# A change to a kernel

A Trainium2 kernel in raw Bass. Each change is traced through the code before it is run; then its result is given, and at the end why.

## The inputs

The reference program's inputs, by name, type and shape:

~~~text
L0_attn_x: float32 [8, 512, 128]
L0_attn_w_qkv: float32 [128, 384]
L0_attn_w_out: float32 [128, 128]
L0_attn_b_out: float32 [128]
L0_ffn_w_gate: float32 [352, 128]
L0_ffn_w_up: float32 [352, 128]
L0_ffn_w_down: float32 [128, 352]
L1_attn_Wq: float32 [128, 128]
L1_attn_bq: float32 [128]
L1_attn_Wk: float32 [128, 128]
L1_attn_bk: float32 [128]
L1_attn_Wv: float32 [128, 128]
L1_attn_bv: float32 [128]
L1_attn_Wo: float32 [128, 128]
L1_attn_bo: float32 [128]
L1_ffn_Wr1: float32 [128, 32]
L1_ffn_br1: float32 [32]
L1_ffn_Wr2: float32 [32, 8]
L1_ffn_br2: float32 [8]
L1_ffn_Ws1: float32 [128, 512]
L1_ffn_bs1: float32 [512]
L1_ffn_Ws2: float32 [512, 128]
L1_ffn_bs2: float32 [128]
L1_ffn_We1: float32 [8, 128, 512]
L1_ffn_be1: float32 [8, 512]
L1_ffn_We2: float32 [8, 512, 128]
L1_ffn_be2: float32 [8, 128]
~~~

## The kernel

This version passes the check below. Parts that the changes do not touch are left out, as marked.

~~~python
import concourse.bass as bass
from concourse import mybir
from concourse.alu_op_type import AluOpType as ALU
from contextlib import ExitStack
FP32 = mybir.dt.float32
BF16 = mybir.dt.bfloat16
I32 = mybir.dt.int32
U32 = mybir.dt.uint32
ACT = mybir.ActivationFunctionType
AX = mybir.AxisListType
P = 128
B, T = 8, 512
NT = T // P
# ... lines 14 to 22 left out
E, FE = 8, 512
EC = FE // P
EPS = 1e-5
SCALE = 1.0 / float(HD) ** 0.5
SLOTS = 16
NEX = 2
NMX = 3
# ... lines 30 to 36 stand in the diff
NW = 4
LAST = B - 1
# ... lines 39 to 48 left out
def phase(l, b):
    if l == 0:
        return max(0, 2 * b - 1)
    return 2 * b + 2 if b < LAST else 2 * B - 1
class Banks:
# ... lines 54 to 58 left out
        return self.at(name)
    def at(self, name):
# ... lines 61 to 67 stand in the diff
            return ctx.enter_context(nc.sbuf_tensor(name, shape, dt))
        def sem(name):
            return ctx.enter_context(nc.semaphore(name))
        ident = sb("ident", [P, P])
# ... lines 72 to 81 left out
        w2_sb = sb("w2_sb", [P, EC, P])
        b2_sb = sb("b2_sb", [E + 1, P])
# ... lines 84 to 95 stand in the diff
        veps = [sb("veps0", [P, NT]), sb("veps1", [P, NT])]
        rstd = [sb("rstd0", [P, NT]), sb("rstd1", [P, NT])]
        qk_f = sb("qk_f", [P, 2, T])
        parts = sb("parts", [P, NP, 2, T], BF16)
        vs = [sb("vs0", [P, NT, NH, 2 * VW]), sb("vs1", [P, NT, NH, 2 * VW])]
        qs = [sb("qs0", [P, NH, T], BF16), sb("qs1", [P, NH, T], BF16)]
        ks = [sb("ks0", [P, NH, T], BF16), sb("ks1", [P, NH, T], BF16)]
        qm = [sb("qm0", [P, NH // 4, T], BF16), sb("qm1", [P, NH // 4, T], BF16)]
        km = [sb("km0", [P, NH // 4, T], BF16), sb("km1", [P, NH // 4, T], BF16)]
        nm = [sb("nm0", [P, NT, NH]), sb("nm1", [P, NT, NH])]
        nm_hl = sb("nm_hl", [NH // 2, 2, 2, T], BF16)
        ex = sb("ex", [P, NEX, HG, T])
# ... lines 108 to 121 left out
        hs = sb("hs", [P, EC, T])
        r1_sb = sb("r1_sb", [32, T])
        lg, lsort, le = sb("lg", [P, NT, E]), sb("lsort", [P, NT, E]), sb("le", [P, NT, E])
        lidx, lidxf = sb("lidx", [P, NT, E], U32), sb("lidxf", [P, NT, E])
        gsum, gpair, e2 = sb("gsum", [P, NT]), sb("gpair", [P, NT, 2]), sb("e2", [P, NT])
        tg = sb("tg", [P, B, 2, NT])
        oh = sb("oh", [P, B, 2, NT, E])
# ... lines 129 to 131 left out
        w9T = sb("w9T", [E + 1, T])
        count = sb("count", [P, E])
        place, picked = sb("place", [P, NT, E]), sb("picked", [P, 2, NT, E])
        pos = sb("pos", [P, B, 2, NT])
        pos_i = sb("pos_i", [P, B, 2, NT], I32)
# ... lines 137 to 154 stand in the diff
        acc = ctx.enter_context(nc.psum_tensor("sums", [P, 512], FP32))
        mx = [ctx.enter_context(nc.psum_tensor(f"mx{i}", [P, 2, 512], FP32)) for i in range(NMX)]
        ring, pairs, row_sets = Banks(1), Banks(NMX), Banks(1)
        ring_full, ring_free = sem("ring_full"), sem("ring_free")
        acc_free = sem("acc_free")
        mx_full = [sem(f"mx_full{i}") for i in range(NMX)]
        mx_free = [sem(f"mx_free{i}") for i in range(NMX)]
        weights_in, fp4_in, qkv0_in = sem("weights_in"), sem("fp4_in"), sem("qkv0_in")
        consts_set, vec_set = sem("consts_set"), sem("vec_set")
        fp4_done, ones_set = sem("fp4_done"), sem("ones_set")
        x_in = sem("x_in")
        var_ready = [sem("var_ready0"), sem("var_ready1")]
        rstd_ready = [sem("rstd_ready0"), sem("rstd_ready1")]
        xn_ready = [sem("xn_ready0"), sem("xn_ready1")]
        acc0_ready, macc_ready = sem("acc0_ready"), sem("macc_ready")
        qk_split, p3_ready = sem("qk_split"), sem("p3_ready")
        early_out, late_out = sem("early_out"), sem("late_out")
        max_in = [[sem(f"max_in{l}_{g}") for g in range(4)] for l in range(2)]
        stack_in = [[sem(f"stack_in{l}_{h}") for h in range(2)] for l in range(2)]
        rows_in = [[sem(f"rows_in{l}_{h}") for h in range(2)] for l in range(2)]
        pv_done = sem("pv_done")
        xq_ready, h_ready = sem("xq_ready"), sem("h_ready")
        rounded = sem("rounded")
        xq_scaled, h_scaled, high_ready = sem("xq_scaled"), sem("h_scaled"), sem("high_ready")
# ... lines 179 to 185 stand in the diff
        yb_in, fb_in, result_out = [sem("yb_in0"), sem("yb_in1")], [sem("fb_in0"), sem("fb_in1")], sem("result_out")
        summed = sem("summed")
# ... lines 188 to 190 left out
        def wait(eng, s, value):
            if value > 0:
                eng.wait_ge(s, value)
        def ring_read(eng, name):
            eng.wait_ge(ring_free, ring.at(name)[1] + 1)
# ... lines 196 to 206 left out
        def _(pe):
            def to_ring(name):
                _, before = ring.take(name)
                wait(pe, ring_free, before)
                return ring_bank
            def transpose_tiles(name, src, cols=P):
                bank = to_ring(name)
                for t in range(NT):
                    done = pe.transpose(bank[0:cols, t * P:(t + 1) * P], src(t), ident[:, :])
                done.then_inc(ring_full, 1)
            def product(name, lhsT, rhs, rows=P, width=T):
                bank = to_ring(name)
                pe.matmul(bank[0:rows, 0:width], lhsT, rhs, start=True, stop=True).then_inc(ring_full, 1)
            def token_product(name, src, w, width=P):
# ... lines 221 to 223 left out
                done.then_inc(ring_full, 1)
            def to_pair(name):
                p, before = pairs.take(name)
                wait(pe, mx_free[p], before)
# ... lines 228 to 260 left out
            def ffn_down(b):
# ... lines 262 to 267 left out
                done.then_inc(ring_full, 1)
# ... lines 269 to 310 left out
            def sums_transposed(l, b, t):
# ... lines 312 to 314 left out
                for i in range(4):
                    done = pe.transpose(bank[:, i * P:(i + 1) * P], pv_sb[:, i % 2, (t + i // 2) * P:(t + i // 2 + 1) * P], ident[:, :])
                done.then_inc(ring_full, 1)
            def attention_transposed(l, b):
                ring_read(pe, ("oT", l, b, 2))
                transpose_tiles(("aT", l, b), lambda t: att[:, t, :])
            def attention_out(l, b):
                ring_read(pe, ("aT", l, b))
# ... lines 323 to 329 stand in the diff
            def k1(b):
                product(("k1", b), wk1_sb[:, :], xnT[1][:, :])
# ... lines 332 to 335 left out
            def router_logits(b):
                ring_read(pe, ("r1", b))
# ... lines 338 to 344 left out
            def ranks(b):
# ... lines 346 to 352 left out
                done.then_inc(ring_full, 1)
# ... lines 354 to 356 left out
            def shared_out(b):
                ring_read(pe, ("wT", b))
                pair_read(pe, ("H", b, 1))
                bank = to_ring(("o", b))
                for t in range(NT):
                    for c in range(EC):
                        pe.matmul(bank[:, t * P:(t + 1) * P], hs[:, c, t * P:(t + 1) * P], w2_sb[:, c, :], start=c == 0, stop=False)
# ... lines 364 to 373 stand in the diff
                ring_read(pe, ("T", i))
                bank, full = to_pair(("TH", i))
                for c in range(EC):
                    done = pe.matmul(bank[:, c // 2, c % 2 * TS:(c % 2 + 1) * TS], wbuf[i % NW][:, c * P:(c + 1) * P], xgT[i % 2],
                                     start=True, stop=True)
                done.then_inc(full, 1)
            def tile_out(i):
                pair_read(pe, ("TH", i))
                bank = to_ring(("TO", i))
# ... lines 383 to 386 left out
                done.then_inc(ring_full, 1)
# ... lines 388 to 478 left out
            def turn_a(b):
                for k in range(SLOTS):
# ... lines 481 to 488 left out
                    if b >= 1:
                        maxima(1, b - 1, k)
# ... lines 491 to 498 stand in the diff
                        score_pair(1, b - 1, k, 0)
                    else:
# ... lines 501 to 510 left out
            def tile_step(i):
                if i == 0:
                    tile_in(0)
                if i + 1 < NTILE:
                    tile_in(i + 1)
                if i < NTILE:
                    tile_hidden(i)
                if i >= 1:
                    tile_out(i - 1)
# ... lines 520 to 525 left out
            pe.wait_ge(vec_set, 1)
            for n, (name, a) in enumerate((("wg", 0), ("wu", 3))):
# ... lines 528 to 531 left out
                done.then_inc(ring_full, 1)
# ... lines 533 to 536 left out
            done.then_inc(ring_full, 1)
            quantized_x(0)
            for u in range(SLOTS):
                if u == 2:
                    ring_read(pe, "wd")
# ... lines 542 to 550 left out
            pe.wait_ge(weights_in, 16 * N_WEIGHT_DMAS)
            for b in range(B):
# ... lines 553 to 560 stand in the diff
                score_pair(1, LAST, k, 0)
# ... lines 562 to 570 left out
        def _(act):
            def from_ring(name):
                act.wait_ge(ring_full, ring.at(name)[1] + 1)
# ... lines 574 to 581 left out
            def values0(b):
                bank = from_ring(("v0", b))
                wait(act, pv_done, slot_of(0, b - 1, SLOTS) if b else 0)
                act.copy(vs[0][:, :, :, VW:VW + HD].rearrange("p t h d -> p (t h) d"),
                         bank[:, :].rearrange("p (n d) -> p n d", d=HD)).then_inc(ring_free, 1)
            def qk_out(l, b, m):
                wait(act, p3_ready, phase(l, b))
# ... lines 589 to 596 left out
            def shared_hidden(b, i):
                bank, free = from_pair(("H", b, i))
                if b == 0:
                    act.wait_ge(zero_out, 16 * NZERO)
                c = 2 * i
                act.activation(hs[:, c, :], bank[:, 0, :], ACT.Silu, bias=b1_sb[:, c:c + 1])
                act.activation(hs[:, c + 1, :], bank[:, 1, :], ACT.Silu, bias=b1_sb[:, c + 1:c + 2]).then_inc(free, 1)
            def exponentials(l, b, k, i):
                s = slot_of(l, b, k)
                if i == 0:
                    wait(act, pv_done, s - NEX + 1)
# ... lines 608 to 612 left out
            def max_rows(l, b, half):
                layer, batches = rows_before(l, b)
                wait(act, rows_in[layer][half], batches * N_ROWS)
# ... lines 616 to 622 left out
                act.activation(le[:, :, :], le[:, :, :], ACT.Exp).then_inc(le_ready, 1)
# ... lines 624 to 629 stand in the diff
                    done = act.activation(hm[i % 2][:, c, :], bank[:, c // 2, c % 2 * TS:(c % 2 + 1) * TS], ACT.Silu,
                                          bias=wbuf[i % NW][:, FE + EC * P + c:FE + EC * P + c + 1])
                done.then_inc(free, 1)
# ... lines 633 to 709 left out
            def turn_a(b):
                for k in range(SLOTS):
                    if b <= LAST:
                        exponentials(0, b, k, 0)
                    work_a(b, k, "a")
# ... lines 715 to 722 stand in the diff
                        exponentials(1, b - 1, k, 0)
                    work_b(b, k, "a")
# ... lines 725 to 730 stand in the diff
                    act.dma_start(work[0:n, (a + c) * P:(a + c + 1) * P], w[f:f + n, :]).then_inc(fp4_in, 16)
# ... lines 732 to 735 left out
            act.wait_ge(vec_set, 1)
# ... lines 737 to 747 left out
            for b in range(B):
# ... lines 749 to 756 stand in the diff
                if k == 9:
# ... lines 758 to 763 left out
        def _(dve):
            def from_ring(name):
                dve.wait_ge(ring_full, ring.at(name)[1] + 1)
# ... lines 767 to 771 left out
            def norm_stats(l, b):
                src = x_sb if l == 0 else x1
                if l == 0:
                    dve.wait_ge(x_in, b * 16 + 16)
                wait(dve, xn_ready[l], b)
# ... lines 777 to 783 left out
                dve.tensor_scalar(veps[l][:, :], mv[l][:, :, 1], EPS, None, ALU.add).then_inc(var_ready[l], 1)
            def split_first(l, b):
                s = phase(l, b)
                wait(dve, early_out, s * N_EARLY)
                wait(dve, late_out, s * N_LATE)
# ... lines 789 to 795 left out
            def values1(b):
                bank = from_ring(("v1", b))
                wait(dve, pv_done, slot_of(1, b - 1, SLOTS) if b else 0)
                dve.tensor_tensor(vs[1][:, :, :, VW:VW + HD], bank[:, :].rearrange("p (t h d) -> p t h d", t=NT, d=HD),
                                  bv_sb[:, :].rearrange("p (h d) -> p h d", d=HD).unsqueeze(1).broadcast_to([P, NT, NH, HD]),
                                  ALU.add).then_inc(ring_free, 1)
# ... lines 802 to 830 left out
            def quantize_x(b, step):
                src = xn[0][:, :, :].rearrange("p t c -> p (t c)")
                dst = xq[:, :, :].rearrange("p t c -> p (t c)")
                if step == 0:
                    dve.wait_ge(xn_ready[0], b + 1)
                    wait(dve, ring_full, ring.at(("xqT", b - 1))[1] + 1 if b else 0)
                    wait(dve, xq_ready, b)
                    wait(dve, h_ready, 2 * b)
                    dve.drain()
                    quantize_scales(src, T, qsc[0])
                if step == 1:
                    wait(dve, h_ready, 2 * b)
                    quantize_binades(dst, src, T).then_inc(xq_scaled, 1)
            def quantize_h(b, i, step):
                h = h_sb[:, 2 * i:2 * i + 2, :].rearrange("p t f -> p (t f)")
                if step == 0:
                    wait(dve, xq_ready, b + 1)
                    wait(dve, h_ready, 2 * b + i - 1)
                    dve.drain()
                    quantize_scales(h, 2 * F0, qsc[i])
                if step == 1:
                    wait(dve, h_ready, 2 * b + i)
                    quantize_binades(h, h, 2 * F0).then_inc(h_scaled, 1)
            def ffn_up(b, i):
# ... lines 855 to 857 left out
                dve.tensor_tensor(h, h, bank[:, :, 0:F0], ALU.mult).then_inc(free, 1)
            def ffn_down(b):
# ... lines 860 to 862 left out
                dve.tensor_tensor(a, a, bank[:, :], ALU.add).then_inc(ring_free, 1)
            def maxima(l, b, u):
                g, t = u // NT, u % NT
                for i in range(2):
                    bank, free = from_pair(("M", l, b, u, i))
                    h = 4 * g + 2 * i
                    dve.tensor_reduce(nm[l][:, t, h:h + 2], bank[:, :, :], AX.X, ALU.max, negate=True).then_inc(free, 1)
            def max_rows(l, b, half):
                bank = from_ring(("m", l, b, half))
                dve.wait_ge(high_ready, row_sets.at((l, b, half))[1] + 1)
                dve.tensor_tensor(nm_hl[:, half, 1, :], bank[0:NH // 2, :], nm_hl[:, half, 0, :], ALU.subtract).then_inc(ring_free, 1)
            def sums_divided(l, b, t):
# ... lines 875 to 879 left out
                dve.tensor_tensor(att[:, t:t + 2, :].rearrange("p t (i q d) -> p (t i) q d", q=2, d=HD), heads[:, :, :, 0:HD],
                                  r.unsqueeze(3).broadcast_to([P, NH, 2, HD]), ALU.mult).then_inc(ring_free, 1)
            def add_projection(l, b):
                bank = from_ring(("out", l, b))
                if l == 0:
                    wait(dve, macc_ready, b)
                    wait(dve, xn_ready[1], b)
# ... lines 887 to 890 left out
                dve.tensor_tensor(dst.rearrange("p t c -> p (t c)"), res.rearrange("p t c -> p (t c)"),
                                  bank[:, :], ALU.add).then_inc(ring_free, 1)
            def router_sort(b):
                bank = from_ring(("lg", b))
                dve.tensor_tensor(lg[:, :, :], bank[:, 0:NT * E].rearrange("p (t e) -> p t e", e=E),
                                  br2_sb[:, :].unsqueeze(1).broadcast_to([P, NT, E]), ALU.add).then_inc(ring_free, 1)
# ... lines 897 to 900 left out
                dve.tensor_tensor(le[:, :, :], lsort[:, :, :], lsort[:, :, 0:1].broadcast_to([P, NT, E]), ALU.subtract).then_inc(lgd_ready, 1)
            def router_choice(b):
                for t in range(NT):
                    dve.max_index(lidx[:, t, :], lsort[:, t, :], lg[:, t, :])
# ... lines 905 to 910 stand in the diff
                dve.drain()
                wait(dve, ring_full, ring.at(("rank", b - 1))[1] + 1 if b else 0)
                dve.tensor_tensor(mask[:, 0:NT, :], oh[:, b, 0, :, :], oh[:, b, 1, :, :], ALU.add).then_inc(mask_ready, 1)
            def gate_difference(b):
                dve.wait_ge(le_ready, b + 1)
                dve.tensor_reduce(gsum[:, :], le[:, :, :], AX.X, ALU.add)
# ... lines 917 to 919 left out
                dve.tensor_tensor(gpair[:, :, :], le[:, :, 0:2], gsum[:, :].unsqueeze(2).broadcast_to([P, NT, 2]), ALU.mult)
                dve.drain()
                dve.tensor_tensor(e2[:, :], gpair[:, :, 0], gpair[:, :, 1], ALU.subtract).then_inc(gd_ready, 1)
            def router_weights(b):
# ... lines 924 to 930 left out
                wait(dve, ring_full, ring.at(("wT", b - 1))[1] + 1 if b else 0)
                dve.tensor_tensor(w9[:, :, 1:E + 1], wa[:, :, :], wb[:, :, :], ALU.add).then_inc(w9_ready, 1)
            def places(b):
# ... lines 934 to 937 left out
                dve.tensor_tensor(count[:, :], count[:, :], bank[:, NT * E:NT * E + E], ALU.add).then_inc(ring_free, 1)
                for c in range(2):
                    dve.tensor_tensor(picked[:, c, :, :], oh[:, b, c, :, :], place[:, :, :], ALU.mult)
                dve.drain()
                dve.tensor_reduce(pos[:, b, :, :], picked[:, :, :, :], AX.X, ALU.add)
                dve.drain()
                dve.tensor_copy(pos_i[:, b, :, :], pos[:, b, :, :]).then_inc(pos_ready, 1)
            def shared_out(b):
# ... lines 946 to 948 left out
                dve.tensor_tensor(m, m, bank[:, :], ALU.add).then_inc(ring_free, 1)
            def tile_table():
                def over(a):
# ... lines 952 to 960 stand in the diff
                dve.tensor_scalar(tiles_i[:, :], n_exp[:, :], float(TS - 1), None, ALU.add)
# ... lines 962 to 964 left out
                dve.tensor_copy(tiles[:, :], tiles_i[:, :])
# ... lines 966 to 1007 stand in the diff
                    tile_in(0)
                if i + 1 < NTILE:
                    tile_in(i + 1)
                if i >= 1:
                    tile_out(i - 1)
            def combine(b):
                if b < LAST:
                    dve.wait_ge(fb_in[b % 2], 16 * (b // 2 + 1))
                    dst = fb[b % 2]
# ... lines 1017 to 1023 stand in the diff
                                                        ALU.mult, ALU.add)
                    if c == 0:
                        dve.drain()
                done.then_inc(summed, 1)
# ... lines 1028 to 1072 left out
            def work_b(b, k, place):
# ... lines 1074 to 1100 left out
                else:
# ... lines 1102 to 1106 left out
                    if at == (14, "b"):
                        places(b)
# ... lines 1109 to 1115 stand in the diff
                    work_a(b, k, "b")
# ... lines 1117 to 1124 stand in the diff
                    work_b(b, k, "b")
                    if b + 1 <= LAST:
# ... lines 1127 to 1145 left out
            dve.memset(w9[:, :, 0:1], 1.0).then_inc(vec_set, 1)
# ... lines 1147 to 1175 left out
            dve.wait_ge(weights_in, 16 * N_WEIGHT_DMAS)
            for b in range(B):
# ... lines 1178 to 1185 stand in the diff
                combine(b)
            sums_divided(1, LAST, 0)
# ... lines 1188 to 1191 left out
        def _(pool):
            def normalize(l, b):
                src = x_sb if l == 0 else x1
                pool.wait_ge(var_ready[l], b + 1)
                pool.tensor_tensor(rstd[l][:, :], veps[l][:, :], minus_half[:, :], ALU.pow).then_inc(rstd_ready[l], 1)
                pool.wait_ge(rstd_ready[l], b + 1)
                if b >= 1:
                    if l == 0:
                        pool.wait_ge(xq_ready, b)
# ... lines 1201 to 1208 stand in the diff
                    ring_read(pool, ("out", 0, b - 2))
                pool.tensor_tensor(acc0[:, b % 2, :, :], x_sb[:, :, :], bo_sb[0][:, :].unsqueeze(1).broadcast_to([P, NT, P]),
                                   ALU.add).then_inc(acc0_ready, 1)
            def residual1(b):
                if b >= 2:
                    pool.wait_ge(base_out, 16 * (b - 1))
                pool.tensor_tensor(macc[:, b % 2, :, :], x1[:, :, :], bo_sb[1][:, :].unsqueeze(1).broadcast_to([P, NT, P]),
                                   ALU.add).then_inc(macc_ready, 1)
# ... lines 1217 to 1223 left out
            def round_and_scale(d, n, qsc, done, count):
                for op in (ALU.add, ALU.subtract):
                    pool.tensor_tensor(d, d, binade[:, 0:n], op).then_inc(rounded, 1)
                    pool.wait_ge(rounded, 2 * count + (1 if op == ALU.add else 2))
                d3 = d.rearrange("p (k q) -> p k q", q=QB)
                pool.tensor_tensor(d3, d3, per_block(qsc, n), ALU.mult).then_inc(done, 1)
            def round_x(b):
                pool.wait_ge(xq_scaled, b + 1)
                round_and_scale(xq[:, :, :].rearrange("p t c -> p (t c)"), T, qsc[0], xq_ready, 3 * b)
# ... lines 1233 to 1235 left out
            def scatter(b):
                pool.wait_ge(pos_ready, b + 1)
                if b == 0:
                    pool.wait_ge(zero_out, 16 * NZERO)
                for c in range(2):
# ... lines 1241 to 1264 stand in the diff
                    pool.memset(rows[:, first:NH:2, :].bitcast(FP32), value).then_inc(ones_set, 1)
                    pool.wait_ge(ones_set, l * 4 + n + 1)
            pool.memset(work[:, :], 0.0).then_inc(consts_set, 1)
            pool.memset(ident[:, :], 0.0).then_inc(consts_set, 1)
            pool.memset(upper_f[:, :], 1.0).then_inc(consts_set, 1)
            pool.wait_ge(consts_set, 3)
            pool.affine_select(out=ident[:, :], in_=ident[:, :], compare_op=ALU.not_equal, fill=1.0,
                               base=0, pattern=[[-1, P]], channel_multiplier=1).then_inc(consts_set, 1)
            pool.affine_select(out=upper_f[:, :], in_=upper_f[:, :], compare_op=ALU.is_gt, fill=0.0,
                               base=0, pattern=[[1, P]], channel_multiplier=-1)
# ... lines 1275 to 1281 stand in the diff
            normalize(0, 0)
            set_ones(0)
# ... lines 1284 to 1290 left out
            for b in range(B):
# ... lines 1292 to 1305 left out
                    round_h(b + 1, 0)
                if b + 2 <= LAST:
# ... lines 1308 to 1323 stand in the diff
            def load_x(b):
                if b >= 1:
                    sp.wait_ge(acc0_ready, b)
                    sp.wait_ge(xn_ready[0], b)
                sp.dma_start(x_sb[:, :, :], x[b].rearrange("(t p) c -> p t c", p=P)).then_inc(x_in, 16)
            def by_row(l, b, m):
                return scratch[b % 2, l, m].rearrange("h (d n) t -> (h d) n t", n=8)
            def store_early(l, b):
                sp.wait_ge(qk_split, phase(l, b) + 1)
                q, k = by_row(l, b, 0), by_row(l, b, 1)
                for i in range(2):
                    sp.dma_start(q[:, 2 * i:2 * i + 2, :], parts[:, i:i + 1, 0, :].broadcast_to([P, 2, T])).then_inc(early_out, 16)
                    sp.dma_start(k[:, 2 * i:2 * i + 2, :], parts[:, 0:2, 1, :]).then_inc(early_out, 16)
            def store_late(l, b):
                sp.wait_ge(p3_ready, phase(l, b) + 1)
                q, k = by_row(l, b, 0), by_row(l, b, 1)
                sp.dma_start(q[:, 4:6, :], parts[:, 0:2, 0, :]).then_inc(late_out, 16)
                sp.dma_start(q[:, 6:8, :], parts[:, 2:3, 0, :].broadcast_to([P, 2, T])).then_inc(late_out, 16)
                sp.dma_start(k[:, 4:6, :], parts[:, 2:3, 1, :].broadcast_to([P, 2, T])).then_inc(late_out, 16)
                sp.dma_start(k[:, 6:8, :], parts[:, 0:2, 1, :]).then_inc(late_out, 16)
                for m in range(2):
                    sp.dma_start(rest[b % 2, l, m].rearrange("h d t -> (h d) t"), parts[:, NP - 1, m, :]).then_inc(late_out, 16)
            def load_max(l, b):
                sp.wait_ge(early_out, (phase(l, b) + 1) * N_EARLY)
                if b >= 1:
                    p, before = pairs.at(("M", l, b - 1, SLOTS - 1, 1))
                    sp.wait_ge(mx_full[p], before + 1)
                for g in range(4):
                    for m, dst in ((0, qm[l]), (1, km[l])):
                        src = scratch[b % 2, l, m, 4 * g:4 * g + 4].rearrange("h (d n) t -> (h d) n t", n=8)
                        sp.dma_start(dst[:, g, :], src[:, 0:EARLY, :]).then_inc(max_in[l][g], 16)
            def load_stacks(l, b, half):
                if half == 0:
                    sp.wait_ge(late_out, (phase(l, b) + 1) * N_LATE)
                if b >= 1:
                    sp.wait_ge(pv_done, slot_of(l, b - 1, 8 * half + 8))
                for m, dst in ((1, ks[l]), (0, qs[l])):
                    for u in range(2):
                        heads = slice(half * 8 + u, half * 8 + 8, 2)
                        sp.dma_start(dst[main_rows(u), heads, :], scratch[b % 2, l, m, heads].rearrange("h r t -> r h t")).then_inc(stack_in[l][half], 16)
                        sp.dma_start(dst[rest_rows(u), heads, :], rest[b % 2, l, m, heads].rearrange("h d t -> d h t")).then_inc(stack_in[l][half], 16)
            def load_rows(l, b, half):
                ring_read(sp, ("m", l, b, half))
                for a in range(2):
# ... lines 1368 to 1373 stand in the diff
            def store_result(b):
                sp.wait_ge(summed, b + 1)
                src = fb[b % 2] if b < LAST else macc[:, LAST % 2, :, :]
                sp.dma_start(out[b].rearrange("(t p) c -> p t c", p=P), src).then_inc(result_out, 16)
            load_x(0)
            sp.dma_start(wqkv_sb[:, :], w_qkv).then_inc(qkv0_in, 16)
            for dst, src in [(wo_sb[0][:, :], w_out0), (wo_sb[1][:, :], woT),
# ... lines 1381 to 1385 left out
                             (wr1_sb[:, :], wr1), (br1_sb[:, :], br1.rearrange("(p a) -> p a", a=1)),
                             (wr2_sb[:, :], wr2), (br2_sb[:, :], br2.partition_broadcast(P)),
                             (w1_sb[:, :], w1s), (b1_sb[:, :], b1s), (w2_sb[:, :, :], w2s), (b2_sb[:, :], b2)]:
                sp.dma_start(dst, src).then_inc(weights_in, 16)
# ... lines 1390 to 1392 left out
            sp.wait_ge(ones_set, 4)
            load_stacks(0, 0, 0)
# ... lines 1395 to 1404 stand in the diff
                    load_rows(0, b, 1)
                if b >= 2:
# ... lines 1407 to 1428 left out
                    load_rows(0, b + 1, 0)
                store_early(1, b)
# ... lines 1431 to 1447 stand in the diff
                    sp.wait_ge(base_out, 16 * (b + 1))
                    sp.dma_start(fb[b % 2], base[b].rearrange("(t p) c -> p t c", p=P)).then_inc(fb_in[b % 2], 16)
# ... lines 1450 to 1452 left out
def kernel(**inputs):
# ... lines 1454 to 1461 left out
    arrays = {
# ... lines 1463 to 1465 left out
        "wqT": a("L1_attn_Wq").T, "wkT": a("L1_attn_Wk").T, "wvT": a("L1_attn_Wv").T, "woT": a("L1_attn_Wo").T,
        "bq": a("L1_attn_bq"), "bk": a("L1_attn_bk"), "bv": a("L1_attn_bv"), "bo": a("L1_attn_bo"),
        "wr1": a("L1_ffn_Wr1"), "br1": a("L1_ffn_br1"), "wr2": a("L1_ffn_Wr2"), "br2": a("L1_ffn_br2"),
        "w1s": a("L1_ffn_Ws1"), "b1s": a("L1_ffn_bs1").reshape(EC, P).T,
        "w2s": a("L1_ffn_Ws2").reshape(EC, P, P).transpose(1, 0, 2),
        "wmoe": np.concatenate([w1, w2, b1], axis=2).reshape(E * P, WROW),
        "b2": np.concatenate([a("L1_ffn_bs2")[None], a("L1_ffn_be2")]),
    }
    arrays = {name: np.ascontiguousarray(v) for name, v in arrays.items()}
    nc = bacc.Bacc("TRN2", target_bir_lowering=False, num_devices=1)
# ... lines 1476 to 1485 stand in the diff
~~~

## The check

Each version is built for the chip and then run in the instruction-level simulator with its race detector on. The run must end, and the outputs must be finite and agree with the reference within bounds. A version can fail by a data race, a semaphore race, a deadlock, NaN or inf, wrong values, a read of memory that it has not written, or a refusal by the build. The simulator fills memory that was never written with NaN and refuses most reads of bytes that still belong to an earlier tile.

## Change 1, to the kernel above

~~~diff
--- before.py
+++ after.py
@@ -30,7 +30,11 @@
 TWO_ONES = 1.0 + 127 * 2.0 ** -16
 CAP = B * T
 ROWS = E * CAP
-NZERO = ROWS // (16 * P)
+XW = P + 2
+ZR = 8
+NZERO = ROWS // (ZR * P)
+PLANE = B * T + 1
+FIRST_TILE = 6
 TS = 256
 NTILE = 2 * CAP // TS + E - 1
 WROW = FE + EC * P + EC
@@ -61,7 +65,7 @@
         i = self.place[name]
         return i % self.n, i // self.n
 def two_layers(nc, x, w_qkv, w_out0, b_out0, w_gate, w_up, w_down, wqT, wkT, wvT, woT, bq, bk, bv, bo,
-               wr1, br1, wr2, br2, w1s, b1s, w2s, wmoe, b2, scratch, rest, xsort, ysort, base, out):
+               wr1, br1, wr2, br2, w1s, b1s, w2s, wmoe, b2, scratch, rest, xsort, y2, base, out):
     ctx = ExitStack()
     with ctx:
         def sb(name, shape, dt=FP32):
@@ -84,12 +88,12 @@
         wgT, wuT = sb("wgT", [P, F0]), sb("wuT", [P, F0])
         wdT = sb("wdT", [P, 3, P])
         iota8, ebase = sb("iota8", [P, E]), sb("ebase", [P, E])
-        iota_t, prow = sb("iota_t", [P, NTILE]), sb("prow", [P, 2])
+        iota_t, token = sb("iota_t", [P, NTILE]), sb("token", [P, NT])
         minus_half = sb("minus_half", [P, NT])
         upper_f = sb("upper_f", [P, P])
         upper, ones = sb("upper", [P, P], BF16), sb("ones", [P, P], BF16)
         x_sb = sb("x_sb", [P, NT, P])
-        xn = [sb("xn0", [P, NT, P]), sb("xn1", [P, NT, P])]
+        xn = [sb("xn0", [P, NT, P]), sb("xn1", [P, NT, XW])]
         xnT = [sb("xnT0", [P, T]), sb("xnT1", [P, T])]
         stats = [sb("stats0", [P, NT, 6]), sb("stats1", [P, NT, 6])]
         mv = [sb("mv0", [P, NT, 2]), sb("mv1", [P, NT, 2])]
@@ -137,18 +141,20 @@
         tiles_i, tiles = sb("tiles_i", [P, E], I32), sb("tiles", [P, E])
         n_exp, ends, shift = sb("n_exp", [P, E]), sb("ends", [P, E]), sb("shift", [P, E])
         one8 = sb("one8", [P, E])
-        t_exp, t_row, row = sb("t_exp", [P, NTILE]), sb("t_row", [P, NTILE]), sb("row", [P, NTILE, 2])
-        w_idx, x_idx = sb("w_idx", [P, NTILE], I32), sb("x_idx", [P, NTILE, 2], I32)
-        y_idx = sb("y_idx", [P, B, 2, NT], I32)
+        t_exp, t_row = sb("t_exp", [P, NTILE]), sb("t_row", [P, NTILE])
+        w_row, x_row = sb("w_row", [P, NTILE], I32), sb("x_row", [P, NTILE], I32)
+        plane = [sb("plane0", [P, 2]), sb("plane1", [P, 2])]
+        y_row = sb("y_row", [P, NTILE, 2], I32)
         spare = [qs[0][:, :, :].rearrange("p h t -> p (h t)").bitcast(FP32), ks[0][:, :, :].rearrange("p h t -> p (h t)").bitcast(FP32)]
         wbuf = [spare[i // 2][:, i % 2 * WROW:(i % 2 + 1) * WROW] for i in range(NW)]
-        xg = [spare[i][:, 2 * WROW:2 * WROW + 2 * P] for i in range(2)]
-        xgT = [spare[i][:, 2 * WROW + 2 * P:2 * WROW + 4 * P] for i in range(2)]
-        yo = [spare[i][:, 2 * WROW + 4 * P:2 * WROW + 6 * P] for i in range(2)]
+        xg = [spare[i][:, 2 * WROW:2 * WROW + 2 * XW].rearrange("p (h c) -> p h c", c=XW) for i in range(2)]
+        xgT = [spare[i][:, 2 * WROW + 2 * XW:2 * WROW + 2 * XW + 2 * P] for i in range(2)]
+        yo = [spare[i][:, 2 * WROW + 2 * XW + 2 * P:2 * WROW + 2 * XW + 4 * P] for i in range(2)]
         hm = [work[:, 0:EC * TS].rearrange("p (c t) -> p c t", c=EC),
               h_sb[:, :, :].rearrange("p t f -> p (t f)")[:, 0:EC * TS].rearrange("p (c t) -> p c t", c=EC)]
-        prod = spare[0][:, 2 * WROW + 6 * P:2 * WROW + 6 * P + B * 2 * NT * E]
-        after = spare[1][:, 2 * WROW + 6 * P:2 * WROW + 6 * P + NTILE * E].rearrange("p (i e) -> p i e", e=E)
+        over_tiles = [spare[i][:, 2 * WROW + 2 * XW + 4 * P:2 * WROW + 2 * XW + 4 * P + NTILE * E].rearrange("p (i e) -> p i e", e=E)
+                      for i in range(2)]
+        after, used = over_tiles
         yb = [spare[i][:, 0:2 * T].rearrange("p (c t d) -> p c t d", c=2, t=NT) for i in range(2)]
         fb = [spare[i][:, 2 * T:3 * T].rearrange("p (t d) -> p t d", t=NT) for i in range(2)]
         ring_bank = ctx.enter_context(nc.psum_tensor("ring", [P, 512], FP32))
@@ -179,7 +185,7 @@
         lgd_ready, le_ready, gd_ready, e2_ready = sem("lgd_ready"), sem("le_ready"), sem("gd_ready"), sem("e2_ready")
         mask_ready, w9_ready, pos_ready = sem("mask_ready"), sem("w9_ready"), sem("pos_ready")
         scattered, zero_out, base_out = sem("scattered"), sem("zero_out"), sem("base_out")
-        tiles_ready = sem("tiles_ready")
+        tiles_ready, y_row_ready = sem("tiles_ready"), sem("y_row_ready")
         w_in = [sem(f"w_in{i}") for i in range(NW)]
         xg_in = [sem(f"xg_in{i}") for i in range(2)]
         y_out = [sem("y_out0"), sem("y_out1")]
@@ -323,7 +329,7 @@
                 token_product(("out", l, b), attT, wo_sb[l][:, :])
             def norm1(b):
                 pe.wait_ge(xn_ready[1], b + 1)
-                transpose_tiles(("xT1", b), lambda t: xn[1][:, t, :])
+                transpose_tiles(("xT1", b), lambda t: xn[1][:, t, 0:P])
             def q1(b):
                 ring_read(pe, ("xT1", b))
                 product(("q1", b), wq1_sb[:, :], xnT[1][:, :])
@@ -364,10 +370,10 @@
                     done = pe.matmul(bank[:, t * P:(t + 1) * P], w9T[:, t * P:(t + 1) * P], b2_sb[:, :], start=False, stop=True)
                 done.then_inc(ring_full, 1)
             def tile_in(i):
-                pe.wait_ge(xg_in[i % 2], (i // 2 + 1) * 32)
+                pe.wait_ge(xg_in[i % 2], (i // 2 + 1) * 16)
                 bank = to_ring(("T", i))
                 for h in range(2):
-                    done = pe.transpose(bank[:, h * P:(h + 1) * P], xg[i % 2][:, h * P:(h + 1) * P], ident[:, :])
+                    done = pe.transpose(bank[:, h * P:(h + 1) * P], xg[i % 2][:, h, 0:P], ident[:, :])
                 done.then_inc(ring_full, 1)
             def tile_hidden(i):
                 pe.wait_ge(w_in[i % NW], (i // NW + 1) * 16)
@@ -491,8 +497,8 @@
                     flush_sums()
                     if b <= LAST:
                         pending.append((slot_of(0, b, k), 0, b, k))
-                    else:
-                        tile_step(k)
+                    elif k >= FIRST_TILE:
+                        tile_step(k - FIRST_TILE)
             def turn_b(b):
                 for k in range(SLOTS):
                     if b >= 1:
@@ -553,8 +559,8 @@
                 turn_a(b)
                 turn_b(b)
             turn_a(B)
-            for i in range(SLOTS, NTILE + 1):
-                if i == SLOTS:
+            for i in range(SLOTS - FIRST_TILE, NTILE + 1):
+                if i == SLOTS - FIRST_TILE:
                     max_rows(1, LAST, 1)
                 tile_step(i)
             for k in range(SLOTS):
@@ -624,6 +630,10 @@
             def router_tanh(b):
                 act.wait_ge(gd_ready, b + 1)
                 act.activation(e2[:, :], e2[:, :], ACT.Tanh, scale=0.25).then_inc(e2_ready, 1)
+            def clear_rows(i):
+                if i < NZERO:
+                    act.dma_start(xsort[i * ZR * P:(i + 1) * ZR * P, :].rearrange("(p r) c -> p (r c)", p=P),
+                                  hs[:, 0:3, :].rearrange("p c t -> p (c t)")[:, 0:ZR * XW]).then_inc(zero_out, 16)
             def tile_hidden(i):
                 bank, free = from_pair(("TH", i))
                 for c in range(EC):
@@ -715,8 +725,10 @@
                     if b <= LAST:
                         exponentials(0, b, k, 1)
                     work_a(b, k, "b")
-                    if b > LAST:
-                        tile_hidden(k)
+                    if b == 0:
+                        clear_rows(k)
+                    if b > LAST and k >= FIRST_TILE:
+                        tile_hidden(k - FIRST_TILE)
             def turn_b(b):
                 for k in range(SLOTS):
                     if b >= 1:
@@ -725,6 +737,8 @@
                     if b >= 1:
                         exponentials(1, b - 1, k, 1)
                     work_b(b, k, "b")
+                    if b == 0:
+                        clear_rows(SLOTS + k)
             act.wait_ge(consts_set, 1)
             for a, w in ((0, w_gate), (3, w_up)):
                 for c, (f, n) in enumerate(FC):
@@ -749,8 +763,8 @@
                 turn_a(b)
                 turn_b(b)
             turn_a(B)
-            for i in range(SLOTS, NTILE):
-                if i == SLOTS:
+            for i in range(SLOTS - FIRST_TILE, NTILE):
+                if i == SLOTS - FIRST_TILE:
                     max_rows(1, LAST, 1)
                 tile_hidden(i)
             for k in range(SLOTS):
@@ -905,6 +919,7 @@
                 dve.drain()
                 dve.tensor_copy(lidxf[:, :, :], lidx[:, :, :])
                 dve.drain()
+                dve.tensor_copy(xn[1][:, :, P + 1], lidxf[:, :, 0])
                 for c in range(2):
                     dve.tensor_tensor(oh[:, b, c, :, :], iota8[:, :].unsqueeze(1).broadcast_to([P, NT, E]),
                                       lidxf[:, :, c:c + 1].broadcast_to([P, NT, E]), ALU.is_equal)
@@ -952,9 +967,6 @@
                     return a[:, :].unsqueeze(1).broadcast_to([P, NTILE, E])
                 def each(a):
                     return a[:, :].unsqueeze(2).broadcast_to([P, NTILE, E])
-                def both(a):
-                    return a[:, :].unsqueeze(2).broadcast_to([P, NTILE, 2])
-                p3 = prod[:, 0:NTILE * E].rearrange("p (i e) -> p i e", e=E)
                 dve.drain()
                 dve.tensor_tensor(n_exp[:, :], count[:, :], ebase[:, :], ALU.subtract)
                 dve.drain()
@@ -966,42 +978,31 @@
                 dve.drain()
                 dve.tensor_tensor_scan(ends[:, :], one8[:, :], tiles[:, :], 0.0, ALU.mult, ALU.add)
                 dve.drain()
-                dve.tensor_tensor(shift[:, :], ends[:, :], tiles[:, :], ALU.subtract)
                 dve.tensor_tensor(after[:, :, :], each(iota_t), over(ends), ALU.is_ge)
                 dve.drain()
-                dve.scalar_tensor_tensor(shift[:, :], shift[:, :], float(TS), ebase[:, :], ALU.mult, ALU.subtract)
                 dve.tensor_reduce(t_exp[:, :], after[:, :, :], AX.X, ALU.add)
-                dve.tensor_tensor(p3, after[:, :, :], over(tiles), ALU.mult)
+                dve.tensor_tensor(used[:, :, :], after[:, :, :], over(tiles), ALU.mult)
                 dve.drain()
                 dve.tensor_scalar(t_exp[:, :], t_exp[:, :], float(E - 1), None, ALU.min)
-                dve.tensor_reduce(t_row[:, :], p3, AX.X, ALU.add)
+                dve.tensor_reduce(t_row[:, :], used[:, :, :], AX.X, ALU.add)
                 dve.drain()
                 dve.tensor_tensor(t_row[:, :], iota_t[:, :], t_row[:, :], ALU.subtract)
-                dve.drain()
-                dve.scalar_tensor_tensor(row[:, :, :], both(t_row), float(TS), prow[:, :].unsqueeze(1).broadcast_to([P, NTILE, 2]),
-                                         ALU.mult, ALU.add)
-                dve.tensor_scalar(w_idx[:, :], t_exp[:, :], float(P), prow[:, 0:1], ALU.mult, ALU.add)
-                dve.drain()
-                dve.scalar_tensor_tensor(row[:, :, :], both(t_exp), float(CAP), row[:, :, :], ALU.mult, ALU.add)
-                dve.drain()
-                dve.tensor_scalar(x_idx[:, :, :], row[:, :, :], float(ROWS - 1), None, ALU.min).then_inc(tiles_ready, 1)
-            def result_rows():
-                o3 = oh[:, :, :, :, :].rearrange("p b c t e -> p (b c t) e")
-                p3 = prod[:, :].rearrange("p (n e) -> p n e", e=E)
-                n = B * 2 * NT
-                dve.tensor_tensor(p3, o3, shift[:, :].unsqueeze(1).broadcast_to([P, n, E]), ALU.mult)
-                dve.drain()
-                dve.tensor_reduce(own_shift, p3, AX.X, ALU.add)
-                dve.drain()
-                dve.tensor_tensor(y_idx[:, :, :, :].rearrange("p b c t -> p (b c t)"), pos[:, :, :, :].rearrange("p b c t -> p (b c t)"),
-                                  own_shift, ALU.add).then_inc(tiles_ready, 1)
-            own_shift = after[:, 0:8, :].rearrange("p i e -> p (i e)")
+                dve.tensor_scalar(w_row[:, :], t_exp[:, :], float(P), None, ALU.mult)
+                dve.drain()
+                dve.tensor_scalar(t_row[:, :], t_row[:, :], float(TS), None, ALU.mult)
+                dve.drain()
+                dve.scalar_tensor_tensor(t_row[:, :], t_exp[:, :], float(CAP), t_row[:, :], ALU.mult, ALU.add)
+                dve.drain()
+                dve.tensor_scalar(x_row[:, :], t_row[:, :], float(ROWS - TS), None, ALU.min).then_inc(tiles_ready, 1)
             def tile_in(i):
                 bank = from_ring(("T", i))
                 dve.tensor_copy(xgT[i % 2], bank[:, 0:TS]).then_inc(ring_free, 1)
+                dve.tensor_scalar(plane[i % 2][:, :], xg[i % 2][:, :, P + 1], t_exp[:, i:i + 1], float(PLANE), ALU.not_equal, ALU.mult)
+                dve.drain()
+                dve.tensor_tensor(y_row[:, i, :], plane[i % 2][:, :], xg[i % 2][:, :, P], ALU.add).then_inc(y_row_ready, 1)
             def tile_out(i):
                 bank = from_ring(("TO", i))
-                wait(dve, y_out[i % 2], i // 2 * 16)
+                wait(dve, y_out[i % 2], i // 2 * 32)
                 dve.tensor_copy(yo[i % 2], bank[:, 0:TS]).then_inc(ring_free, 1)
             def tile_step(i):
                 if i == 0:
@@ -1017,7 +1018,7 @@
                 else:
                     dve.drain()
                     dst = macc[:, LAST % 2, :, :]
-                dve.wait_ge(yb_in[b % 2], 16 * 8 * (b // 2 + 1))
+                dve.wait_ge(yb_in[b % 2], 32 * (b // 2 + 1))
                 for c in range(2):
                     for t in range(NT):
                         done = dve.scalar_tensor_tensor(dst[:, t, :], yb[b % 2][:, c, t, :], tg[:, b, c, t:t + 1], dst[:, t, :],
@@ -1109,7 +1110,6 @@
                     if at == (14, "c"):
                         router_weights(b)
                         tile_table()
-                        result_rows()
             def turn_a(b):
                 for k in range(SLOTS):
                     work_a(b, k, "a")
@@ -1117,8 +1117,8 @@
                     if b >= 1:
                         maxima(1, b - 1, k)
                     work_a(b, k, "c")
-                    if b > LAST:
-                        tile_step(k)
+                    if b > LAST and k >= FIRST_TILE:
+                        tile_step(k - FIRST_TILE)
             def turn_b(b):
                 for k in range(SLOTS):
                     work_b(b, k, "a")
@@ -1178,8 +1178,8 @@
                 turn_a(b)
                 turn_b(b)
             turn_a(B)
-            for i in range(SLOTS, NTILE + 1):
-                if i == SLOTS:
+            for i in range(SLOTS - FIRST_TILE, NTILE + 1):
+                if i == SLOTS - FIRST_TILE:
                     max_rows(1, LAST, 1)
                 tile_step(i)
             for b in range(LAST):
@@ -1201,8 +1201,10 @@
                     else:
                         pool.wait_ge(scattered, 16 * 8 * b)
                     ring_read(pool, (f"xT{l}", b - 1))
+                if l == 1:
+                    pool.tensor_scalar(xn[1][:, :, P], token[:, :], float(b * T + 1), None, ALU.add)
                 for t in range(NT):
-                    done = pool.tensor_scalar(xn[l][:, t, :], src[:, t, :], mv[l][:, t, 0:1], rstd[l][:, t:t + 1], ALU.subtract, ALU.mult)
+                    done = pool.tensor_scalar(xn[l][:, t, 0:P], src[:, t, :], mv[l][:, t, 0:1], rstd[l][:, t:t + 1], ALU.subtract, ALU.mult)
                 done.then_inc(xn_ready[l], 1)
             def residual0(b):
                 if b >= 2:
@@ -1241,24 +1243,12 @@
                     for t in range(NT):
                         pool.indirect_dma_start(out=xsort[:, :], out_offset=bass.IndirectOffsetOnAxis(ap=pos_i[:, b, c, t:t + 1], axis=0),
                                                 in_=xn[1][:, t, :], in_offset=None).then_inc(scattered, 16)
-            def fetch_weights(i):
-                if i >= NW:
-                    pool.wait_ge(ring_full, ring.at(("TO", i - NW))[1] + 1)
-                pool.indirect_dma_start(out=wbuf[i % NW], out_offset=None, in_=wmoe[:, :],
-                                        in_offset=bass.IndirectOffsetOnAxis(ap=w_idx[:, i:i + 1], axis=0)).then_inc(w_in[i % NW], 16)
-            def fetch_tokens(i):
-                if i >= 2:
-                    pool.wait_ge(ring_full, ring.at(("T", i - 2))[1] + 1)
+            def scatter_results(i):
+                pool.wait_ge(y_row_ready, i + 1)
+                ring_read(pool, ("TO", i))
                 for h in range(2):
-                    pool.indirect_dma_start(out=xg[i % 2][:, h * P:(h + 1) * P], out_offset=None, in_=xsort[:, :],
-                                            in_offset=bass.IndirectOffsetOnAxis(ap=x_idx[:, i, h:h + 1], axis=0)).then_inc(xg_in[i % 2], 16)
-            def fetch_results(b):
-                if b >= 2:
-                    pool.wait_ge(summed, b - 1)
-                for c in range(2):
-                    for t in range(NT):
-                        pool.indirect_dma_start(out=yb[b % 2][:, c, t, :], out_offset=None, in_=ysort[:, :],
-                                                in_offset=bass.IndirectOffsetOnAxis(ap=y_idx[:, b, c, t:t + 1], axis=0)).then_inc(yb_in[b % 2], 16)
+                    pool.indirect_dma_start(out=y2[:, :], out_offset=bass.IndirectOffsetOnAxis(ap=y_row[:, i, h:h + 1], axis=0),
+                                            in_=yo[i % 2][:, h * P:(h + 1) * P], in_offset=None).then_inc(y_out[i % 2], 16)
             def set_ones(l):
                 for n, (rows, first, value) in enumerate([(qs[l][0:HALF], 1, 0.0), (ks[l][0:32], 1, 0.0),
                                                           (ks[l][32:HALF], 1, TWO_ONES), (ks[l][HALF:HALF + 32], 0, TWO_ONES)]):
@@ -1275,7 +1265,7 @@
             pool.iota(iota8[:, :], pattern=[[1, E]], base=0, channel_multiplier=0, allow_small_or_imprecise_dtypes=True)
             pool.iota(ebase[:, :], pattern=[[CAP, E]], base=0, channel_multiplier=0, allow_small_or_imprecise_dtypes=True)
             pool.iota(iota_t[:, :], pattern=[[1, NTILE]], base=0, channel_multiplier=0, allow_small_or_imprecise_dtypes=True)
-            pool.iota(prow[:, :], pattern=[[P, 2]], base=0, channel_multiplier=1,
+            pool.iota(token[:, :], pattern=[[P, NT]], base=0, channel_multiplier=1,
                       allow_small_or_imprecise_dtypes=True).then_inc(consts_set, 1)
             pool.memset(minus_half[:, :], -0.5).then_inc(consts_set, 1)
             pool.wait_ge(consts_set, 6)
@@ -1308,16 +1298,8 @@
                     normalize(0, b + 2)
                     residual0(b + 2)
             scatter(LAST)
-            pool.wait_ge(scattered, 16 * 8 * B)
-            pool.wait_ge(tiles_ready, 1)
             for i in range(NTILE):
-                fetch_weights(i)
-                fetch_tokens(i)
-            pool.wait_ge(tiles_ready, 2)
-            pool.wait_ge(y_out[0], 16 * ((NTILE + 1) // 2))
-            pool.wait_ge(y_out[1], 16 * (NTILE // 2))
-            for b in range(B):
-                fetch_results(b)
+                scatter_results(i)
             pool.wait_ge(result_out, 16 * B)
         @block.sync
         def _(sp):
@@ -1368,6 +1350,17 @@
                     for u in range(2):
                         r = max_row(u, a)
                         sp.dma_start(qs[l][r:r + 1, half * 8 + u:half * 8 + 8:2, :], nm_hl[u:NH // 2:2, half, a, :]).then_inc(rows_in[l][half], 16)
+            def fetch_weights(i):
+                first = sp.value_load(w_row[0:1, i:i + 1], min_val=0, max_val=(E - 1) * P)
+                if i >= NW:
+                    sp.wait_ge(ring_full, ring.at(("TO", i - NW))[1] + 1)
+                sp.dma_start(wbuf[i % NW], wmoe[bass.ds(first, P), :]).then_inc(w_in[i % NW], 16)
+            def fetch_tokens(i):
+                first = sp.value_load(x_row[0:1, i:i + 1], min_val=0, max_val=ROWS - TS)
+                if i >= 2:
+                    sp.wait_ge(ring_full, ring.at(("T", i - 2))[1] + 1)
+                    sp.wait_ge(y_row_ready, i - 1)
+                sp.dma_start(xg[i % 2], xsort[bass.ds(first, TS), :].rearrange("(h p) c -> p h c", p=P)).then_inc(xg_in[i % 2], 16)
             def store_base(b):
                 ring_read(sp, ("out", 1, b))
                 sp.dma_start(base[b].rearrange("(t p) c -> p t c", p=P), macc[:, b % 2, :, :]).then_inc(base_out, 16)
@@ -1395,10 +1388,6 @@
             load_stacks(0, 0, 1)
             load_x(1)
             sp.wait_ge(ones_set, 8)
-            sp.wait_ge(vec_set, 1)
-            for i in range(NZERO):
-                sp.dma_start(xsort[i * 16 * P:(i + 1) * 16 * P, :].rearrange("(p r) c -> p (r c)", p=P),
-                             hs[:, :, :].rearrange("p c t -> p (c t)")).then_inc(zero_out, 16)
             load_rows(0, 0, 0)
             for b in range(B + 1):
                 if b <= LAST:
@@ -1431,17 +1420,27 @@
                 load_max(1, b)
                 store_late(1, b)
                 load_stacks(1, b, 0)
+            store_base(LAST - 1)
+            sp.wait_ge(tiles_ready, 1)
+            sp.wait_ge(scattered, 16 * 8 * B)
+            for i in range(NW - 1):
+                fetch_weights(i)
             for i in range(NTILE):
                 if i == 4:
-                    store_base(LAST - 1)
-                if i == 8:
                     load_rows(1, LAST, 0)
-                if i == SLOTS - 1:
+                if i == 12:
                     load_rows(1, LAST, 1)
-                ring_read(sp, ("TO", i))
-                sp.dma_start(ysort[i * TS:(i + 1) * TS, :].rearrange("(h p) c -> p h c", p=P),
-                             yo[i % 2].rearrange("p (h c) -> p h c", c=P)).then_inc(y_out[i % 2], 16)
+                fetch_tokens(i)
+                if i + NW - 1 < NTILE:
+                    fetch_weights(i + NW - 1)
+            sp.wait_ge(y_out[0], 32 * ((NTILE + 1) // 2))
+            sp.wait_ge(y_out[1], 32 * (NTILE // 2))
             for b in range(B):
+                if b >= 2:
+                    sp.wait_ge(summed, b - 1)
+                for c in range(2):
+                    first = c * PLANE + 1 + b * T
+                    sp.dma_start(yb[b % 2][:, c, :, :], y2[first:first + T, :].rearrange("(t p) c -> p t c", p=P)).then_inc(yb_in[b % 2], 16)
                 if b < LAST:
                     if b >= 2:
                         sp.wait_ge(result_out, 16 * (b - 1))
@@ -1476,10 +1475,10 @@
     args = {name: nc.dram_tensor(name, v.shape, FP32, kind="ExternalInput").ap() for name, v in arrays.items()}
     scratch = nc.dram_tensor("scratch", (2, 2, 2, NH, HALF, T), BF16, kind="Internal").ap()
     rest = nc.dram_tensor("rest", (2, 2, 2, NH, HD, T), BF16, kind="Internal").ap()
-    xsort = nc.dram_tensor("xsort", (ROWS, P), FP32, kind="Internal").ap()
-    ysort = nc.dram_tensor("ysort", (NTILE * TS, P), FP32, kind="Internal").ap()
+    xsort = nc.dram_tensor("xsort", (ROWS, XW), FP32, kind="Internal").ap()
+    y2 = nc.dram_tensor("y2", (2 * PLANE, P), FP32, kind="Internal").ap()
     base = nc.dram_tensor("base", (B, T, P), FP32, kind="Internal").ap()
     out = nc.dram_tensor("out", (B, T, P), FP32, kind="ExternalOutput").ap()
-    two_layers(nc, **args, scratch=scratch, rest=rest, xsort=xsort, ysort=ysort, base=base, out=out)
+    two_layers(nc, **args, scratch=scratch, rest=rest, xsort=xsort, y2=y2, base=base, out=out)
     r = run_bass_kernel_spmd(nc, [arrays], core_ids=[0])
     return r.results[0]["out"]
~~~

### Trace

1. The hunks, in order.
 - Constants: XW=130, ZR=8, NZERO=32768/1024=32, PLANE=4097, FIRST_TILE=6. `NW = 4` is unchanged, and NTILE=8192/256+7=39.
 - Buffers: `xn[1]` grows to 130 columns; `token`, `w_row`, `x_row`, `plane` and `y_row` are new; `xg`, `xgT`, `yo`, `after` and `used` are re-cut from `spare`. `y_row_ready` is new.
 - PE: `norm1` and `tile_in` slice 0:P, `xg_in` counts 16 per tile, and tiles start at slot 6.
 - ACT: `clear_rows` issues the zeroing DMAs, and tiles shift by 6.
 - DVE: the expert id goes into column P+1, the table is rewritten, `tile_in` computes `y_row`, `y_out` counts 32, `yb_in` counts 32.
 - Pool: column P is written, the gathers go, and `scatter_results` arrives.
 - SP: `fetch_weights` and `fetch_tokens` with loaded registers, a new tile loop, and plain reads of `y2`.
 - DRAM: `xsort` is (32768,130), `y2` is (8194,128).

2. Is the cut of `spare` in bounds? Each half holds 8192 bf16 = 4096 fp32. WROW=512+512+4=1028, so `xg` is 2056..2315, `xgT` 2316..2571, `yo` 2572..2827, and the table takes 39*8=312 up to 3139. `xg` and `yo` lie clear of `wbuf`. In bounds.

3. Who writes the two extra columns of `xn[1]` before the scatter? Pool writes column P under `if l == 1:`, after `pool.wait_ge(scattered, 16 * 8 * b)` for b>=1. DVE writes P+1 in `router_choice`, well before its `pos_ready` increment, and `scatter` waits on `pos_ready`. The chain from `xn_ready[1]` through the logits puts DVE's write after Pool's. Every one of the 130 columns has a writer.

4. Do the indices fit? `token` is t*128+p, so column P is b*512+1+t*128+p, at most 4096. Plane 1 adds 4097, reaching 8193, the last row of `y2`. Empty rows give 0 or 4097, which no result read touches: reads start at `c * PLANE + 1 + b * T`. `w_row` is at most 7*128=896, and 896+128=1024 rows of `wmoe`. `x_row` is capped at ROWS-256. Values and bounds agree.

5. Do tiles past the last used one damage anything? With all `ends` passed, `t_exp` is clamped to 7 and `t_row` restarts at 0, so they re-read expert 7's rows and scatter equal values to equal rows. For a repeat two or more tiles later of the same parity, `wait(dve, y_out[i % 2], i // 2 * 32)` orders it. An adjacent repeat and the shared dummy rows have no wait between their scatters. The Trainium skill (DMA page) says that a row repeated in one DMA keeps one writer's data. This is a possible ordering fault that depends on data, with no wrong value.

6. Zeroing: source `hs[:, 0:3, :]` has 1536 columns and 1040 are used; each destination chunk is 1024 rows seen as [128,1040]. ACT issues 16 in turn_a(0) and 16 in turn_b(0). `shared_hidden(0, ...)` waits for `16 * NZERO` = 512 on the same queue; it would hang if called before turn_b(0) ends. Its call sites are in left-out lines, so nothing is decided here.

7. Reuse of `xg`: SP waits for `ring_full` of ("T", i-2), which covers PE's read, and `y_row_ready >= i-1`, which covers DVE's read of columns P and P+1 of tile i-2. Closed. `yo`: Pool waits `ring_read(pool, ("TO", i))`, and DVE's wait of 32 per pair step covers both scatters. Closed.

8. Can SP's new loop keep up with PE's order? SP runs `for i in range(NW - 1): fetch_weights(i)`, giving weights 0, 1, 2 with no ring wait. Then the loop:
 - i=0: `fetch_tokens(0)`, then `fetch_weights(3)`; 3 < NW, so no wait.
 - i=1: `fetch_tokens(1)`, then `fetch_weights(4)`; 4 >= NW, so `sp.wait_ge(ring_full, ring.at(("TO", 0))[1] + 1)`.
 - i=2: `fetch_tokens(2)`, only after that wait passes.

9. When does PE produce ("TO", 0)? `tile_step(i)` on PE reads: `if i + 1 < NTILE: tile_in(i + 1)`, then `tile_hidden(i)`, then `if i >= 1: tile_out(i - 1)`.
 - Step 0: `tile_in(0)` needs `xg_in[0]` >= 16, given. `tile_in(1)` needs `xg_in[1]` >= 16, given. `tile_hidden(0)` has its weights.
 - Step 1: `tile_in(2)` first: `pe.wait_ge(xg_in[0], (2 // 2 + 1) * 16)` = 32. Only `fetch_tokens(0)` has incremented `xg_in[0]`, so it stands at 16.
 - `tile_out(0)`, which takes ring position ("TO", 0), stands behind that wait on the same queue.

10. Does another path release it? `xg_in` is incremented only in `fetch_tokens`, on SP, and `fetch_tokens(2)` stands behind SP's wait in `fetch_weights(4)`. The ring has one bank, taken in PE's program order, so ("TO", 0) is numbered after ("T", 2); no other increment can bring `ring_full` to its value while PE is stopped. SP waits for PE's `tile_out(0)`; PE waits for SP's `fetch_tokens(2)`. The removed Pool loop had the order weights(i), tokens(i): weights(4) came after tokens(3), so `tile_in(2)` was fed before that wait. Moving weights to three tiles ahead of tokens puts the wait for TO(i-1) ahead of tokens(i+1), while PE needs tokens(i+1) before TO(i-1). The cycle has no data dependence.

11. Could the start shift at slot 6 alter it? It moves only where `tile_step(0)` begins. `load_rows(1, LAST, 0)` at i==4 is never reached by SP, since SP stops at i=1. The second tile step is met in every run.

12. Weighing: steps 3, 4 and 7 close by named waits and counts. Step 5 is a possible unordered overlap of scatters, depending on routing, and comes later, after tile 0's output. Step 6 stays undecided. Steps 8 to 10 give a certain circular wait between SP and PE at tile 1, before any `y2` scatter is issued. The forecast is that the run stops there with both queues waiting.

Verdict before the run: it deadlocks (chance of passing: 3 in 100).

### Result

The version deadlocked.

~~~text
DeadlockException: Deadlock detected!
simulate(): machine quiescent with 11 timeline(s) still parked — deadlock:
  Core 0: PE waits for SP, SP waits for PE.
  Core 0: PE is stuck at I-5944 (EventSemaphore, just before kernel.py:376): xg_in0 (Sem168) is 16 and must be >= 32. SP I-14082 (DMACopy, kernel.py:1363) would add 16, but comes 7 instructions after I-15267, where SP is stuck; 18 more instructions would add to it.
  Core 0: SP is stuck at I-15267 (FusedRegOps, just before kernel.py:1357): ring_full (Sem100) is 238 and must be >= 240. PE I-5946 (Matmult, kernel.py:376) would add 1, but comes 2 instructions after I-5944, where PE is stuck; 82 more instructions would add to it.
  Core 0: PL is stuck at I-12797 (RegisterMove, just before kernel.py:1250): ring_free (Sem101) is 238 and must be >= 240. DVE I-11752 (TensorCopy, kernel.py:999) would add 1, but DVE is stuck at it; 82 more instructions would add to it.
  Core 0: ACT is stuck at I-8831 (Activation, kernel.py:640): mx_full2 (Sem105) is 341 
~~~

## Trying a fix

Steps 8 to 10 found it. PE lacks `fetch_tokens(2)`: xg_in0 is 16, needed 32. SP sits in `fetch_weights(4)`: ring_full is 238, needed 240 for ("TO", 0). Weights may lead tokens by `NW - 2` tiles, because TO(i-2) needs only tokens up to i.

~~~diff
--- before.py
+++ after.py
@@ -1424,5 +1424,5 @@
             sp.wait_ge(tiles_ready, 1)
             sp.wait_ge(scattered, 16 * 8 * B)
-            for i in range(NW - 1):
+            for i in range(NW - 2):
                 fetch_weights(i)
             for i in range(NTILE):
@@ -1432,6 +1432,6 @@
                     load_rows(1, LAST, 1)
                 fetch_tokens(i)
-                if i + NW - 1 < NTILE:
-                    fetch_weights(i + NW - 1)
+                if i + NW - 2 < NTILE:
+                    fetch_weights(i + NW - 2)
             sp.wait_ge(y_out[0], 32 * ((NTILE + 1) // 2))
             sp.wait_ge(y_out[1], 32 * (NTILE // 2))
~~~

Now `fetch_weights(4)` follows `fetch_tokens(2)`, so PE can pass `tile_in(2)` and reach `tile_out(0)`; the same holds for every later tile, and all 39 weight loads remain. The first fault hid two risks: `load_rows(1, LAST, 0)` at i == 4 may wait for a maximum that PE places later, and adjacent scatters may both write dummy rows of `y2`. Neither is shown to fail, so a pass is more likely than not. Chance of passing: 77 in 100.

The patched version failed with a data race.

~~~text
RaceCondition: Single-core race (core 0)
WRITE(y2) without proper synchronization with prior op WRITE(y2) that updates y_out0 to 16, but this WRITE only waited on y_out0 >= 0. Both are SDMA packets (numbered per (queue, engine) ring, over the whole run, in the order their producers registered them): prior is packets on SWDGE queue 0 (qPoolDynamic) engines 0,1,2,3,4,5,6,7,8,9,10,11,12,13,14,15 (#64 on engine 0); current is packets on SWDGE queue 0 (qPoolDynamic) engines 0,1,2,3,4,5,6,7,8,9,10,11,12,13,14,15 (#65 on engine 0): the two DMAs spray these bytes over their engines differently (or the simulator does not know which engine mov [cut]
[cut]
~~~

### A second try, on top of the first

The first deadlock is gone; a fault that it hid now shows. The 64 scatters into `xsort` are #0 to #63 on engine 0, so #64 and #65 are the h = 0 and h = 1 scatters of tile 0. Both likely hold empty rows, whose columns P and P+1 are zero; `y_row` then sends them to row 0, or to 4097 where `t_exp` is not 0. The second waited for no count of y_out0. The change brought this in with `scatter_results`, and step 5 called the shared rows harmless. Adjacent tiles, repeats of expert 7 included, have the same gap. A repair must complete each scatter before the next is issued. Waits on Pool cover both overlaps, where separate dummy rows would leave the repeats. The message is cut after the engines.

~~~diff
--- before.py
+++ after.py
@@ -1247,5 +1247,9 @@
                 pool.wait_ge(y_row_ready, i + 1)
                 ring_read(pool, ("TO", i))
+                if i >= 1:
+                    pool.wait_ge(y_out[(i - 1) % 2], 32 * ((i - 1) // 2 + 1))
                 for h in range(2):
+                    if h == 1:
+                        pool.wait_ge(y_out[i % 2], 32 * (i // 2) + 16)
                     pool.indirect_dma_start(out=y2[:, :], out_offset=bass.IndirectOffsetOnAxis(ap=y_row[:, i, h:h + 1], axis=0),
                                             in_=yo[i % 2][:, h * P:(h + 1) * P], in_offset=None).then_inc(y_out[i % 2], 16)
~~~

Tile i's first scatter waits for both of tile i-1, and its second for 32 * (i // 2) + 16, so one scatter is in flight at a time. Pool waits only for DMAs already issued, so no new cycle forms, and the DVE and SP counts stay. Repeated dummy rows inside one scatter remain but are never read. The i == 4 row load and the final reads are still untested, which keeps the chance below certainty. Chance of passing: 76 in 100.

The patched version passed the check.

The passing run bears out both patches together; neither was passed alone, and the patched version was not run on a chip. The lookahead cures the deadlock. The Pool waits order every overlap between scatters, but also scatters whose rows differ, and give up their overlap. Repeated empty rows inside one scatter stay. "A repair must complete each scatter before the next is issued" is too strong: distinct destination rows would also do. Step 5 called the overlap "a possible ordering fault that depends on data, with no wrong value"; "harmless" keeps only the second half of that.

## Why change 1 failed

Each queue stops at its own wait, as the code shows, so the first cycle holds on any timing and a chip would hang too; that is not run. Before the change Pool issued `fetch_weights(i)` and then `fetch_tokens(i)`, so tokens 0 to 3 preceded the wait of weights 4.

The second rule is that two writes to the same bytes by different DMAs must be ordered, for example by a completion wait between them. One ring does not order a write after an earlier write, and nothing orders writes across engines; the Trainium skill's DMA page gives the completion semaphore as the order a kernel has. Before the change tile results went to `ysort[i * TS:(i + 1) * TS, :]`, separate rows for each tile, so stores in flight together could not meet. The new indices come from the data.

On a chip the shared rows 0 and 4097 are never read and a repeated tile should write equal values, so that overlap need not give a wrong output; that is not run.

The trace in hindsight. Steps 8 to 10 decided the first run.

Step 6 rested on left-out call sites. The result settles it: the run reached the tile phase, so the `zero_out` wait was met.

Step 5 saw the unordered scatters, and they became the second failure once the deadlock was gone. It placed the overlap between adjacent tiles and in the shared dummy rows; the run reported it already between the two halves of tile 0. That these halves share an empty row is inferred: the printed part of the message names no row, but each real token entry has a row of its own in `y2`. That the values are unread or equal does not excuse a pair of writes from the race check. An adjacent repeat of real rows, possible when expert 7 has a single tile, is ordered in the patched version by the same waits; whether the check would have reported it is not run.

Step 11's `load_rows(1, LAST, 0)` at i == 4 was not reached in the first run; the passing run shows that its place does not block SP.

To carry over. When prefetches with different lookaheads are moved onto one in-order queue, write out the first trips of both queues and check that each buffer-reuse wait names a result that its producer can reach with what was issued before that wait, counting the loads for later tiles that the producer waits for first on its own queue. When stores to fixed rows become scatters by index, ask which rows two DMAs in flight can share, padding rows included, and order those DMAs or give them separate rows.
